# A change to a kernel

A Trainium2 kernel in raw Bass. Each change is traced through the code before it is run; then its result is given, and at the end why.

## The inputs

From the reference program:

~~~python
kernel_name = 'mk_prb_d1_jaxref_r8_114a4e'
~~~

The reference program's inputs, by name, type and shape:

~~~text
L0_attn_x: float32 [4, 512, 256]
L0_attn_wq: float32 [256, 2048]
L0_attn_w_down: float32 [256, 128]
L0_attn_w_up: float32 [128, 4096]
L0_attn_wo: float32 [2048, 256]
L0_ffn_gate_w: float32 [8, 256]
L0_ffn_w1: float32 [8, 256, 176]
L0_ffn_w2: float32 [8, 176, 256]
L0_ffn_w3: float32 [8, 256, 176]
L0_ffn_sw1: float32 [256, 176]
L0_ffn_sw2: float32 [176, 256]
L0_ffn_sw3: float32 [256, 176]
~~~

## The kernel

This version passes the check below. Parts that the changes do not touch are left out, as marked.

~~~python
from contextlib import ExitStack
import concourse.bass as bass
import numpy as np
from concourse import mybir
B, T, D = 4, 512, 256
H, DH, DL = 16, 128, 128
E, HID, TOP_K = 8, 176, 2
ROUTED_SCALE = 2.5
ROPE_BASE = 10000.0
EPS = 1e-5
SCALE = DH ** -0.5
P = 128
KD = D // P
NT = T // P
TT = B * NT
PAIRS = H // 2
HIDDEN = (E + 1) * HID
HTILES = -(-HIDDEN // P)
FPAIRS = -(-HTILES // 2)
SLOTS = H * B
# ... lines 21 to 33 stand in the diff
FCOLS = W13 + W2C
PART = [slice(0, W13), slice(W13, FCOLS)]
F32 = mybir.dt.float32
F32R = mybir.dt.float32r
BF16 = mybir.dt.bfloat16
U32 = mybir.dt.uint32
I32 = mybir.dt.int32
ALU = mybir.AluOpType
ACT = mybir.ActivationFunctionType
AX = mybir.AxisListType
# ... lines 44 to 52 left out
    return list(zip(edges, edges[1:]))
def moe_attention_kernel(nc, x_d, attn_d, ffn_d, wdown_d, gate_d, cos_d, sin_d, mask_d, ident_d,
                         iota_d, sel_d, out_d):
    with ExitStack() as ctx:
        def sb(name, shape, dt=F32):
            return ctx.enter_context(nc.sbuf_tensor(name, shape, dt))
        def ps(name, shape):
# ... lines 60 to 67 stand in the diff
        xn_lo = sb("xn_lo", [P, KD, B * T], F32R)
        ct_hi = sb("ct_hi", [P, B * T], F32R)
# ... lines 70 to 76 stand in the diff
        ident = sb("ident", [P, P])
        raw_a = sb("raw_a", [P, ATTN_COLS])
        raw_f = sb("raw_f", [P, FCOLS])
        split = sb("split", [P, W13], F32R)
        xs_hi = sb("xs_hi", [P, D], F32R)
        xs_lo = sb("xs_lo", [P, D], F32R)
        g_hi = sb("g_hi", [P, 2 * P], F32R)
# ... lines 84 to 87 left out
        m_hi = sb("m_hi", [P, 2, 2 * D], F32R)
        m_lo = sb("m_lo", [P, 2, 2 * D], F32R)
        qk_hi = sb("qk_hi", [P, 2, 2, T], F32R)
        qk_lo = sb("qk_lo", [P, 2, 2, T], F32R)
        swapped = sb("swapped", [P, 2, T])
        rot = sb("rot", [P, 2, T])
        probs = sb("probs", [P, 2, PROBS])
        pt_hi = sb("pt_hi", [P, PROBS], F32R)
        pt_lo = sb("pt_lo", [P, PROBS], F32R)
        u_hi = sb("u_hi", [P, T], F32R)
        u_lo = sb("u_lo", [P, T], F32R)
# ... lines 99 to 105 stand in the diff
        ysb = sb("ysb", [P, 2, D])
        bn = sb("bn", [P, NT, 6])
        mv = sb("mv", [P, TT, 2])
        std = sb("std", [P, TT])
        rstd = sb("rstd", [P, 3, TT])
        gate_r = sb("gate_r", [P, KD, E])
        gate = sb("gate", [P, KD, 2 * E], F32R)
        iota = sb("iota", [P, E])
        iota_e = sb("iota_e", [P, E])
        steps_r = sb("steps_r", [P, 2, E])
        steps_t = sb("steps_t", [P, 5, E])
        pick = sb("pick", [P, TOP_K, TT, E])
        best = sb("best", [P, TOP_K, TT])
        best_e = sb("best_e", [P, TT])
        topw = sb("topw", [P, TOP_K, TT])
        tsum = sb("tsum", [P, 2, TT])
        chosen = sb("chosen", [P, TT * E], BF16)
        before = sb("before", [P, P], BF16)
# ... lines 124 to 131 stand in the diff
        qk_bank = ps("qk_proj", [P, T])
        f_bank = ps("ffn", [P, T])
        out_bank = [ps(f"out_acc{i}", [P, 2, D]) for i in range(2)]
        ld_x, ld_const = [sem(f"ld_x{b}") for b in range(B)], sem("ld_const")
        ld_table, ld_a = sem("ld_table"), sem("ld_a")
        ld_raw, st_part = sem("ld_raw"), [sem(f"st_part{n}") for n in range(3)]
        ld_xs, st_y = [sem(f"ld_xs{i}") for i in range(2)], [sem(f"st_y{i}") for i in range(2)]
        ld_w13, ld_w2 = sem("ld_w13"), sem("ld_w2")
        st_zero, st_rows, ld_rows = sem("st_zero"), sem("st_rows"), [sem(f"ld_rows{g}") for g in range(GROUPS)]
        st_out = sem("st_out")
        stats, var_ok, std_ok = sem("stats"), sem("var_ok"), sem("std_ok")
        inv_step = sem("inv_step")
        xn_ok, xt_ok, xhi_ok, xlo_ok = sem("xn_ok"), sem("xt_ok"), sem("xhi_ok"), sem("xlo_ok")
        wd_hi_ok, wd_lo_ok = sem("wd_hi_ok"), sem("wd_lo_ok")
        ct_ok, cthi_ok, ctlo_ok = sem("ct_ok"), sem("cthi_ok"), sem("ctlo_ok")
        c_ok, chi_ok, clo_ok = sem("c_ok"), sem("chi_ok"), sem("clo_ok")
        logit_ok, lcopy_ok, lsum_ok, tanh_ok = sem("logit_ok"), sem("lcopy_ok"), sem("lsum_ok"), sem("tanh_ok")
# ... lines 149 to 154 stand in the diff
        sh_hi_ok, sh_lo_ok = sem("sh_hi_ok"), sem("sh_lo_ok")
        proj_ok, swap_ok = sem("proj_ok"), sem("swap_ok")
        cosm_ok, sinm_ok, rot_ok, rhi_ok, rlo_ok = ([sem(f"{n}_{x}") for x in "qk"] for n in (
            "cosm_ok", "sinm_ok", "rot_ok", "rhi_ok", "rlo_ok"))
        score_ok, max_ok, exp_ok, rsum_ok = sem("score_ok"), sem("max_ok"), sem("exp_ok"), sem("rsum_ok")
        pt_ok, pthi_ok, ptlo_ok = sem("pt_ok"), sem("pthi_ok"), sem("ptlo_ok")
        w_ok, uhi_ok, ulo_ok = sem("w_ok"), sem("uhi_ok"), sem("ulo_ok")
        d_ok, add_ok = sem("d_ok"), sem("add_ok")
        fx_ok, xshi_ok, xslo_ok = sem("fx_ok"), sem("xshi_ok"), sem("xslo_ok")
        hu_ok, th_ok, gated_ok, g_ok = sem("hu_ok"), sem("th_ok"), sem("gated_ok"), sem("g_ok")
        gt_ok, ghi_ok, glo_ok = sem("gt_ok"), sem("ghi_ok"), sem("glo_ok")
        y_ok, yev_ok, ysh_ok, yadd_ok = sem("y_ok"), sem("yev_ok"), sem("ysh_ok"), sem("yadd_ok")
        N_CONST, N_TABLE = 4, 3
# ... lines 168 to 182 stand in the diff
            return ap.bitcast(F32)
        def need(eng, semaphore, value):
            if value > 0:
                eng.wait_ge(semaphore, value)
        def flat(ap):
            return ap.rearrange("p t e -> p (t e)")
        def exists(m):
            return 0 <= m < SLOTS
        def where(m):
            return (m // 8) % 2, (m % 8) // 2, m % 2
        def prep(s):
            q, r = s // 8 + 1, s % 8
            return (q, r) if s >= 0 and q < PAIRS else (None, None)
        def ffn_tile(s):
            return s - F_AT - sum(g < s for g in GAPS) if F_AT <= s <= F_LAST and s not in GAPS else None
        def routed(f):
            return f - STILES if f is not None and f >= STILES else None
        def pro_batch(s):
            return s + LEAD + 1 if 0 <= s + LEAD + 1 < B else None
        LOGITS_AT, PICK_AT, PLACE_AT = -1, 0, 2
        RAW_DMAS = [0]
        for e in (E, *range(E)):
            RAW_DMAS.append(RAW_DMAS[-1] + 2 * len(cuts(e * HID, HID, 2 * P)))
            RAW_DMAS.append(RAW_DMAS[-1] + sum(len(cuts(e * HID + n, m, P)) for n, m in ((0, P), (P, HID - P))))
# ... lines 207 to 216 stand in the diff
        def late(m):
# ... lines 218 to 226 stand in the diff
            def expert_up(e):
                up = raw_f[:, 0:W13].rearrange("p (k w n) -> p k w n", k=KD, w=2)
                for a, z in cuts(e * HID, HID, 2 * P):
                    for w, base in enumerate((W1, W3)):
                        src = ffn_d[a // (2 * P)][:, base:base + 2 * D].rearrange("p (k n) -> p k n", k=KD)
                        at = a % (2 * P)
                        sp.dma_start(up[:, :, w, a - e * HID:z - e * HID],
                                     src[:, :, at:at + z - a]).then_inc(ld_raw, 16)
            def expert_down(e):
                for c in range(2):
                    first, rows = e * HID + c * P, min(P, HID - c * P)
                    for a, z in cuts(first, rows, P):
                        src = ffn_d[a // (2 * P)][a % P:a % P + z - a, W2 + a // P % 2 * D:W2 + a // P % 2 * D + D]
                        sp.dma_start(raw_f[a - first:z - first, W13 + c * D:W13 + c * D + D], src).then_inc(ld_raw, 16)
            for b in range(B):
                sp.dma_start(acc[:, NT * b:NT * b + NT, :],
# ... lines 243 to 248 left out
                    sp.dma_start(raw_a[:, :], attn_d[0]).then_inc(ld_a, 16)
            sp.dma_start(cos_t[:, :], cos_d).then_inc(ld_table, 16)
            sp.dma_start(sin_t[:, :], sin_d).then_inc(ld_table, 16)
            sp.dma_start(mask[:, :], mask_d).then_inc(ld_table, 16)
            sp.wait_ge(zero_ok, 3)
            expert_up(E)
            expert_down(E)
# ... lines 256 to 262 stand in the diff
                sp.wait_ge(m_ok, q)
                sp.dma_start(raw_a[:, :], attn_d[q]).then_inc(ld_a, 16)
            def expert_step(n):
                if n > 0:
                    to = ws_d[(n - 1) // 2].rearrange("p (a c) -> p a c", a=2)
                    c = PART[(n - 1) % 2]
                    sp.wait_ge(part_hi_ok, n)
# ... lines 270 to 277 left out
                        sp.wait_ge(st_part[n % 2 + 1], 16 * (n // 2))
                    (expert_up, expert_down)[n % 2](n // 2)
            def rows_in(t):
                if t >= RTILES:
                    return
                if t == 0:
# ... lines 284 to 289 stand in the diff
                if t >= RTILES:
                    return
                f = STILES + t
                if part == 0:
                    if t == 0:
                        sp.wait_ge(place_ok, 2)
                        sp.wait_ge(st_part[0], 16 * 2 * E)
                        sp.wait_ge(st_part[1], 16 * E)
                        sp.wait_ge(st_part[2], 16 * E)
                    owner_reg[0] = sp.value_load(owner[0:1, t:t + 1], min_val=0, max_val=E - 1)
                    sp.wait_ge(hu_ok, f)
                else:
                    sp.wait_ge(y_ok, f)
# ... lines 303 to 311 stand in the diff
                if s == -LEAD:
                    expert_step(0)
                for n in part_steps(s):
                    expert_step(n + 1)
                q, r = prep(s)
                if s == -1:
# ... lines 318 to 323 stand in the diff
                if f == STILES - 1:
                    rows_in(0)
                    rows_in(1)
                t = routed(f)
                if t is not None:
                    rows_in(t + 2)
# ... lines 330 to 337 stand in the diff
                sp.dma_start(out_d[b].rearrange("(i p) d -> p i d", p=P),
                             acc[:, NT * b:NT * b + NT, :]).then_inc(st_out, 16)
            sp.wait_ge(st_out, 16 * B)
        @block.tensor
        def _(pe):
            def product(out, pairs, start, stop, **kw):
# ... lines 344 to 350 left out
            def value_output(bank):
                for hp in range(2):
                    last = pe.matmul(bank[:, hp * D:hp * D + D], raw_a[:, WUV + hp * DL:WUV + hp * DL + DL],
                                     raw_a[:, WO + hp * D:WO + hp * D + D], start=True, stop=True)
                last.then_inc(m_ok, 1)
            def x_rows(b, k, bank):
                for i in range(NT):
                    pe.wait_ge(xn_ok, NT * b + i + 1)
                    last = pe.transpose(bank[:, i * P:i * P + P], xn[:, NT * b + i, k * P:k * P + P], ident[:, :])
# ... lines 360 to 372 left out
            def logits(b):
                for i in range(NT):
                    t = b * T + i * P
                    c = (NT * b + i) * 2 * E
                    for j, (a, k) in enumerate((a, k) for a in (xn_hi, xn_lo) for k in range(KD)):
# ... lines 378 to 380 left out
            def ranks():
                pe.wait_ge(chosen_ok, 1)
                pe.wait_ge(add_ok, 2)
                pe.matmul(rank_bank[:, 0:TT * E], before[:, :], chosen[:, :], start=True, stop=True)
                pe.matmul(rank_bank[:, TT * E:2 * TT * E], ones[:, :], chosen[:, :], start=True,
# ... lines 386 to 391 left out
            def project(m, which):
# ... lines 393 to 400 left out
                if which == 0:
                    if m == 0:
                        pe.wait_ge(xlo_ok, KD)
                    need(pe, swap_ok, 2 * m)
                    need(pe, cosm_ok[1], m)
# ... lines 406 to 416 left out
            def scores(m, i):
# ... lines 418 to 424 left out
                need(pe, exp_ok, 4 * m + k - 1)
# ... lines 426 to 429 left out
            def transposes(m, j):
# ... lines 431 to 436 left out
                if late(m) and (j or late(m - 1)):
                    if not late(m - 1) and j == 1:
                        pe.wait_ge(yev_ok, RTILES)
                    pe.wait_ge(ptlo_ok, 4 * m + j - 1)
                else:
                    need(pe, ptlo_ok, 4 * m + j)
# ... lines 443 to 447 left out
            def weighted(m, j):
                if not exists(m):
                    return
                if j == 0:
                    need(pe, ulo_ok, m)
                if m == 0:
                    pe.wait_ge(clo_ok, B)
                pe.wait_ge(ptlo_ok, 4 * m + j + 1)
# ... lines 456 to 460 left out
            def head_output(m, h):
# ... lines 462 to 464 left out
                if h == 0:
                    pe.wait_ge(ulo_ok, m + 1)
                    pe.wait_ge(m_lo_ok, m // 8 + 1)
                    if m % 8 == 3 and m // 8 + 1 < PAIRS:
# ... lines 469 to 474 left out
                need(pe, add_ok, NT * (m - 1) + 2 * h + 2)
                c = slice(hp * D, hp * D + D)
                for n in range(2):
                    t = slice((2 * h + n) * P, (2 * h + n + 1) * P)
                    last = product(out_bank[h][:, n, :], [((u_hi[:, t], u_lo[:, t]), (m_hi[:, par, c], m_lo[:, par, c]))],
                                   n == 0, n == 1, skip_group_check=True)
                last.then_inc(d_ok, 1)
            def bank_free(f):
                if f <= STILES:
                    need(pe, ysh_ok, f)
                else:
                    pe.wait_ge(yev_ok, f - STILES)
            def sorted_rows(f):
                t = routed(f)
                if t is None:
                    return
                bank_free(f)
                pe.wait_ge(ld_xs[t % 2], 16 * (t // 2 + 1))
                for k in range(KD):
                    last = pe.transpose(f_bank[:, k * P:k * P + P], xs[:, t % 2, k * P:k * P + P], ident[:, :])
                last.then_inc(fx_ok, 1)
            def hidden(f):
                if f is None:
                    return
                t = routed(f)
                if t is None:
# ... lines 501 to 512 left out
            def hidden_rows(f):
                if f is None:
# ... lines 515 to 519 left out
            def expert_output(f):
                if f is None:
                    return
                t = routed(f)
                pe.wait_ge(glo_ok, f + 1)
                if t is not None:
                    pe.wait_ge(ld_w2, 16 * (t + 1))
                w = [(wt[:, 0, W13 + c * D:W13 + c * D + D], wt[:, 1, W13 + c * D:W13 + c * D + D]) for c in range(2)]
                x = [(g_hi[:, c * P:c * P + P], g_lo[:, c * P:c * P + P]) for c in range(2)]
                product(f_bank[:, 0:D], list(zip(x, w)), True, True).then_inc(y_ok, 1)
            def batch_rows(s):
                b = pro_batch(s)
                if b is None:
# ... lines 533 to 536 left out
            def batch_latents(s):
                b = pro_batch(s)
                if b is None:
# ... lines 540 to 542 left out
                need(pe, ctlo_ok, b)
# ... lines 544 to 546 left out
            for s in range(-LEAD, SLOTS):
                f = ffn_tile(s)
# ... lines 549 to 561 left out
                if s > -LEAD:
# ... lines 563 to 572 left out
                if s == -LEAD:
# ... lines 574 to 581 left out
        def _(ac):
            def m_parts(p_count, parity, bank):
                ac.wait_ge(m_ok, p_count)
# ... lines 585 to 606 left out
            std_of(1, slice(NT, TT))
            def batch_latents(b):
                if b is None:
# ... lines 610 to 612 left out
            def copy_logits():
                ac.wait_ge(logit_ok, B)
                ac.activation(flat(logit), logit_bank[:, 0:TT * 2 * E], ACT.Copy).then_inc(lcopy_ok, 1)
# ... lines 616 to 623 left out
            def expert_parts(n):
                ac.wait_ge(ld_raw, 16 * RAW_DMAS[n + 1])
                need(ac, st_part[0], 16 * n)
                c = PART[n % 2]
                ac.activation(split[:, 0:c.stop - c.start], raw_f[:, c], ACT.Copy).then_inc(part_hi_ok, 1)
            def swap(m, which):
# ... lines 630 to 632 left out
                need(ac, rot_ok[which], m)
# ... lines 634 to 637 left out
            def rot_parts(m, which):
# ... lines 639 to 641 left out
                need(ac, score_ok, 4 * (m - 1))
                ac.activation(qk_hi[:, m % 2, which, :], rot[:, which, :], ACT.Copy).then_inc(rhi_ok[which], 1)
            def exps(m, i):
# ... lines 645 to 648 left out
                if k == 0:
                    need(ac, pt_ok, 4 * (m - 1))
                    need(ac, rsum_ok, m - 3)
# ... lines 652 to 663 left out
            def u_parts(m):
                if not exists(m):
                    return
                need(ac, d_ok, 2 * m)
                ac.wait_ge(w_ok, 4 * (m + 1))
                ac.activation(u_hi[:, :], u_bank[:, :], ACT.Copy).then_inc(uhi_ok, 1)
            def sorted_parts(f):
                t = routed(f)
                if t is None:
                    return
                need(ac, hu_ok, f)
                ac.wait_ge(fx_ok, t + 1)
                ac.activation(xs_hi[:, :], f_bank[:, 0:D], ACT.Copy).then_inc(xshi_ok, 1)
            def tanh(f):
                if f is None:
                    return
                need(ac, gated_ok, f)
                ac.wait_ge(hu_ok, f + 1)
                ac.activation(th[:, :], f_bank[:, 0:HID], ACT.Tanh, scale=0.5).then_inc(th_ok, 1)
            def g_parts(f):
                if f is None:
                    return
                need(ac, y_ok, f)
                ac.wait_ge(gt_ok, f + 1)
                ac.activation(g_hi[:, :], f_bank[:, 0:2 * P], ACT.Copy).then_inc(ghi_ok, 1)
            def result(f):
                t = routed(f)
                if t is None:
                    return
                need(ac, st_y[t % 2], 16 * (t // 2))
                ac.wait_ge(y_ok, f + 1)
                ac.activation(ysb[:, t % 2, :], f_bank[:, 0:D], ACT.Copy).then_inc(yev_ok, 1)
            def weights(s):
                q, r = prep(s)
                if r == 2:
                    need(ac, proj_ok, 16 * (q - 1))
                    ac.wait_ge(ld_a, 16 * (q + 1))
                    ac.activation(wa_hi[:, q % 2, :], raw_a[:, 0:WUV], ACT.Copy).then_inc(wa_hi_ok, 1)
                if r == 3:
                    need(ac, d_ok, 16 * (q - 1))
                    m_parts(q + 1, q % 2, out_bank[0][:, :, :].rearrange("p n d -> p (n d)"))
            for s in range(-LEAD, SLOTS):
                f, b, b1 = ffn_tile(s), pro_batch(s), pro_batch(s - 1)
                result(ffn_tile(s - 1))
# ... lines 708 to 719 left out
                if s > -LEAD:
# ... lines 721 to 730 left out
                if s == -LEAD:
                    shared_parts()
                    batch_latents(b1)
                if s == LOGITS_AT:
                    copy_logits()
                if b is not None:
                    x_high(b, 0, u_bank)
                    x_high(b, 1, pt_bank)
        @block.gpsimd
# ... lines 740 to 746 stand in the diff
            pool.wait_ge(ld_const, 16 * N_CONST)
            pool.tensor_scalar(iota_e[:, :], iota[:, :], 1.0, -float(E), ALU.mult, ALU.add).then_inc(const_ok, 1)
            for n in range(2):
                pool.tensor_scalar(steps_r[:, n, :], iota[:, :], float(P), float(n * E * P), ALU.mult,
                                   ALU.add).then_inc(const_ok, 1)
            for n in range(5):
                pool.tensor_scalar(steps_t[:, n, :], iota[:, :], 1.0, float(n * E), ALU.mult,
                                   ALU.add).then_inc(const_ok, 1)
# ... lines 755 to 765 left out
            def sin_product(m, which):
# ... lines 767 to 771 left out
                pool.tensor_tensor(swapped[:, which, :], swapped[:, which, :], sin_t[:, :],
                                   ALU.mult).then_inc(sinm_ok[which], 1)
            def rotate(m, which):
# ... lines 775 to 778 left out
                pool.tensor_tensor(rot[:, which, :], rot[:, which, :], swapped[:, which, :],
                                   ALU.add).then_inc(rot_ok[which], 1)
            def rot_parts(m, which):
                if not exists(m):
                    return
                pool.wait_ge(rhi_ok[which], m + 1)
                pool.tensor_tensor(qk_lo[:, m % 2, which, :], rot[:, which, :], f32(qk_hi[:, m % 2, which, :]),
                                   ALU.subtract).then_inc(rlo_ok[which], 1)
            def scatter(n):
                k, t = divmod(n, TT)
# ... lines 789 to 808 stand in the diff
                rotate(s + 3, 1)
                rot_parts(s + 3, 0)
                rot_parts(s + 3, 1)
                sin_product(s + 4, 0)
                if s == -LEAD:
                    shared_parts()
                if r == 2:
# ... lines 816 to 823 stand in the diff
        def _(ve):
            steps = {"route": 0, "inv": 0, "adds": 0, "shared": 0, "back": 0}
            def step(ins):
                steps["route"] += 1
                ins.then_inc(route_step, 1)
                ve.wait_ge(route_step, steps["route"])
            def variance(b):
                ve.wait_ge(ld_x[b], 16)
                need(ve, inv_step, b)
                for i in range(NT):
                    last = ve.bn_stats(bn[:, i, :], acc[:, NT * b + i, :])
                last.then_inc(stats, 1)
                ve.wait_ge(stats, b + 1)
                for i in range(NT):
                    last = ve.bn_aggr(mv[:, NT * b + i, :], bn[:, i, :])
                last.then_inc(inv_step, 1)
            def guarded(n, t, b):
                ve.wait_ge(inv_step, b)
                ve.tensor_scalar(rstd[:, 0, t], mv[:, t, 1], EPS, None, ALU.add).then_inc(var_ok, 1)
            def inverse_std(n, t):
                v, r, m = (rstd[:, k, t] for k in range(3))
                ve.wait_ge(std_ok, n + 1)
                step(ve.reciprocal(r, std[:, t]))
                step(ve.tensor_tensor(m, v, r, ALU.mult))
                step(ve.tensor_tensor(m, m, r, ALU.mult))
                step(ve.tensor_scalar(m, m, -0.5, 1.5, ALU.mult, ALU.add))
# ... lines 850 to 856 stand in the diff
                ve.tensor_tensor(xn_lo[:, k, b * T:b * T + T], bank[:, :],
                                 f32(xn_hi[:, k, b * T:b * T + T]), ALU.subtract).then_inc(xlo_ok, 1)
            def latent_low(b, bank):
                ve.wait_ge(cthi_ok, b + 1)
                ve.tensor_tensor(ct_lo[:, b * T:b * T + T], bank,
                                 f32(ct_hi[:, b * T:b * T + T]), ALU.subtract).then_inc(ctlo_ok, 1)
# ... lines 863 to 883 left out
            guarded(1, slice(NT, TT), B)
            m_parts(1, 0, f_bank[:, :])
            inverse_std(1, slice(NT, TT))
            normalised(1)
            def batch_latents(b):
                if b is None:
                    return
# ... lines 891 to 896 stand in the diff
            all_t = [P, TT, E]
            numbers = iota_e[:, :].unsqueeze(1).to_broadcast(all_t)
            def route_scores():
                ve.wait_ge(tanh_ok, 1)
                ve.wait_ge(const_ok, 3 + 1 + 2 + 5)
                step(ve.tensor_scalar(score[:, :, :], score[:, :, :], 0.5, 0.5, ALU.mult, ALU.add))
            def route_best(k):
                of = (score, work)[k]
                step(ve.tensor_reduce(best[:, k, :], of[:, :, :], AX.X, ALU.max))
                step(ve.tensor_tensor(pick[:, k, :, :], of[:, :, :],
                                      best[:, k, :].unsqueeze(2).to_broadcast(all_t), ALU.is_equal))
                step(ve.tensor_tensor(pick[:, k, :, :], pick[:, k, :, :], numbers, ALU.mult))
            def route_pick(k):
                step(ve.tensor_reduce(best_e[:, :], pick[:, k, :, :], AX.X, ALU.min))
                step(ve.tensor_tensor(pick[:, k, :, :], numbers, best_e[:, :].unsqueeze(2).to_broadcast(all_t),
                                      ALU.is_equal))
                if k == 0:
                    step(ve.scalar_tensor_tensor(out=work[:, :, :], in0=pick[:, 0, :, :], scalar=-4.0,
                                                 in1=score[:, :, :], op0=ALU.mult, op1=ALU.add))
                else:
                    ve.tensor_tensor(chosen[:, :].rearrange("p (t e) -> p t e", e=E), pick[:, 0, :, :],
                                     pick[:, 1, :, :], ALU.add).then_inc(chosen_ok, 1)
            def route_weights():
                step(ve.tensor_tensor(tsum[:, 0, :], best[:, 0, :], best[:, 1, :], ALU.add))
                step(ve.tensor_scalar(tsum[:, 0, :], tsum[:, 0, :], 1e-20, None, ALU.add))
                step(ve.reciprocal(tsum[:, 1, :], tsum[:, 0, :]))
                for k in range(TOP_K):
                    last = ve.scalar_tensor_tensor(out=topw[:, k, :], in0=best[:, k, :], scalar=0.5 * ROUTED_SCALE,
                                                   in1=tsum[:, 1, :], op0=ALU.mult, op1=ALU.mult)
                step(last)
            def copy_ranks():
                ve.wait_ge(rank_ok, 1)
                ve.tensor_copy(ranks_of, rank_bank[:, 0:2 * TT * E]).then_inc(rcopy_ok, 1)
            rank = ranks_of[:, 0:TT * E].rearrange("p (t e) -> p t e", e=E)
            count = ranks_of[:, TT * E:].rearrange("p (t e) -> p t e", e=E)
            ends = tiles_of[:, 1, E:2 * E]
            def place_counts():
                ve.wait_ge(rcopy_ok, 1)
                step(ve.tensor_copy(scan[:, 0, TT + 1:2 * TT, :], count[:, 0:TT - 1, :]))
                for n, d in enumerate((1, 2, 4, 8)):
                    step(ve.tensor_tensor(scan[:, (n + 1) % 2, TT:2 * TT, :], scan[:, n % 2, TT:2 * TT, :],
                                          scan[:, n % 2, TT - d:2 * TT - d, :], ALU.add))
            def place_tiles():
                step(ve.tensor_tensor(best_e[:, 0:E], scan[:, 0, 2 * TT - 1, :], count[:, TT - 1, :], ALU.add))
                ve.tensor_tensor(score[:, :, :], scan[:, 0, TT:2 * TT, :], rank, ALU.add)
                step(ve.tensor_tensor(work[:, :, :], best_e[:, 0:E].unsqueeze(1).to_broadcast(all_t),
                                      flat(steps_r[:, :, :]).unsqueeze(2).to_broadcast(all_t), ALU.is_gt))
                step(ve.tensor_reduce(tiles_of[:, 0, E:2 * E], work[:, :, :].rearrange("p t e -> p e t"), AX.X, ALU.add))
            def place_starts():
                for to, of, d in ((1, 0, 1), (2, 1, 2), (1, 2, 4)):
                    step(ve.tensor_tensor(tiles_of[:, to, E:2 * E], tiles_of[:, of, E:2 * E],
                                          tiles_of[:, of, E - d:2 * E - d], ALU.add))
                step(ve.tensor_tensor(tiles_of[:, 2, E:2 * E], ends, tiles_of[:, 0, E:2 * E], ALU.subtract))
                step(ve.scalar_tensor_tensor(out=work[:, :, :],
                                             in0=tiles_of[:, 2, E:2 * E].unsqueeze(1).to_broadcast(all_t),
                                             scalar=float(P), in1=score[:, :, :], op0=ALU.mult, op1=ALU.add))
            def place_rows():
                for k in range(TOP_K):
                    last = ve.tensor_tensor(pick[:, k, :, :], pick[:, k, :, :], work[:, :, :], ALU.mult)
                step(last)
                for k in range(TOP_K):
                    last = ve.tensor_reduce(tsum[:, k, :], pick[:, k, :, :], AX.X, ALU.add)
                step(last)
                ve.tensor_copy(place[:, :, :], tsum[:, :, :]).then_inc(place_ok, 1)
            def place_owners():
# ... lines 962 to 969 stand in the diff
                ve.wait_ge(swap_ok, 2 * m + which + 1)
                need(ve, rlo_ok[which], m)
                ve.tensor_tensor(rot[:, which, :], qk_bank[:, :], cos_t[:, :], ALU.mult).then_inc(cosm_ok[which], 1)
            def rotate(m, which):
                if not exists(m):
                    return
                ve.wait_ge(cosm_ok[which], m + 1)
                ve.wait_ge(sinm_ok[which], m + 1)
                ve.tensor_tensor(rot[:, which, :], rot[:, which, :], swapped[:, which, :],
                                 ALU.add).then_inc(rot_ok[which], 1)
            def row_max(m, i):
# ... lines 981 to 985 left out
                ve.tensor_tensor_reduce(a, a, mask[:, T - n:T], -SCALE, 3e38, ALU.add, ALU.min,
# ... lines 987 to 992 left out
            def pt_parts(m, j):
# ... lines 994 to 998 left out
                ve.tensor_tensor(pt_lo[:, c], turn_bank(m, j)[:, 0:n], f32(pt_hi[:, c]), ALU.subtract).then_inc(ptlo_ok, 1)
            def u_parts(m):
                if not exists(m):
                    return
                if m == 0:
                    ve.wait_ge(st_zero, 16 * 3)
                ve.wait_ge(uhi_ok, m + 1)
                ve.tensor_tensor(u_lo[:, :], u_bank[:, :], f32(u_hi[:, :]), ALU.subtract).then_inc(ulo_ok, 1)
            def add_head(m, h):
# ... lines 1008 to 1012 left out
                need(ve, add_ok, steps["adds"] - 2)
                need(ve, ysh_ok, steps["shared"])
                need(ve, yadd_ok, steps["back"])
                for n in range(2):
                    i = 2 * h + n
                    a = acc[:, NT * b + i, :]
                    ve.scalar_tensor_tensor(out=a, in0=out_bank[h][:, n, :], scalar=rsum[:, m % 4, i:i + 1], in1=a,
                                            op0=ALU.mult, op1=ALU.add).then_inc(add_ok, 1)
# ... lines 1021 to 1026 left out
            def sorted_parts(f):
                t = routed(f)
                if t is None:
                    return
                ve.wait_ge(xshi_ok, t + 1)
                ve.tensor_tensor(xs_lo[:, :], f_bank[:, 0:D], f32(xs_hi[:, :]), ALU.subtract).then_inc(xslo_ok, 1)
            def gate_h(f):
                if f is None:
                    return
                ve.wait_ge(th_ok, f + 1)
                need(ve, g_ok, f)
                ve.scalar_tensor_tensor(out=gated[:, :], in0=th[:, :], scalar=1.0, in1=f_bank[:, 0:HID],
                                        op0=ALU.add, op1=ALU.mult).then_inc(gated_ok, 1)
            def gate_up(f):
                if f is None:
                    return
                ve.wait_ge(gated_ok, f + 1)
                need(ve, gt_ok, f)
                ve.tensor_tensor(g[:, 0:HID], gated[:, :], f_bank[:, HID:UP], ALU.mult).then_inc(g_ok, 1)
            def g_parts(f):
                if f is None:
# ... lines 1048 to 1050 left out
            def add_shared(f):
                if f is None or routed(f) is not None:
                    return
                ve.wait_ge(y_ok, f + 1)
                need(ve, add_ok, steps["adds"])
                a = acc[:, f, :]
                ve.scalar_tensor_tensor(out=a, in0=f_bank[:, 0:D], scalar=0.5, in1=a, op0=ALU.mult,
                                        op1=ALU.add).then_inc(ysh_ok, 1)
                steps["shared"] += 1
            def add_routed(g):
                ve.wait_ge(ld_rows[g], 16 * PER_GROUP)
                need(ve, add_ok, steps["adds"])
# ... lines 1063 to 1069 stand in the diff
                                                op0=ALU.mult, op1=ALU.add).then_inc(yadd_ok, 1)
                steps["back"] += PER_GROUP
            def add_group(s, at):
                if (s, at) in ADDS:
                    add_routed(ADDS[s, at])
            for s in range(-LEAD, SLOTS + 1):
                f, b, b1 = ffn_tile(s), pro_batch(s), pro_batch(s - 1)
# ... lines 1077 to 1079 left out
                add_shared(ffn_tile(s - 1))
# ... lines 1081 to 1092 left out
                if s == PLACE_AT:
                    place_counts()
                    place_tiles()
                if s == PLACE_AT + 1:
                    place_starts()
                    place_rows()
                if s == PLACE_AT + 2:
# ... lines 1100 to 1109 left out
                if s > -LEAD:
# ... lines 1111 to 1115 left out
                if s == PICK_AT + 1:
                    copy_ranks()
                invert_sums(s + 1)
                row_max(s + 2, 1)
                g_parts(f)
                pt_parts(s + 1, 1)
                add_head(s, 0)
# ... lines 1123 to 1128 stand in the diff
                    x_low(b, 0, u_bank)
                    x_low(b, 1, pt_bank)
                    if b + 1 < B:
                        normalised(b + 1)
                add_group(s, END)
def _pairs_of_heads(wq, w_up, wo):
    halves = np.concatenate([np.arange(0, DH, 2), np.arange(1, DH, 2)])
    blob = np.zeros((PAIRS, P, ATTN_COLS), wq.dtype)
    q = wq.reshape(KD, P, PAIRS, 2, DH)[..., halves]
    blob[:, :, WQ:WK] = q.transpose(2, 1, 0, 3, 4).reshape(PAIRS, P, -1)
    kv = w_up.reshape(DL, PAIRS, 2, 2, DH)
    blob[:, :, WK:WUV] = kv[:, :, :, 0, :][..., halves].transpose(1, 0, 2, 3).reshape(PAIRS, P, -1)
    blob[:, :, WUV:WO] = kv[:, :, :, 1, :].transpose(1, 3, 2, 0).reshape(PAIRS, P, -1)
    blob[:, :, WO:] = wo.reshape(PAIRS, 2, DH, D).transpose(0, 2, 1, 3).reshape(PAIRS, P, -1)
    return blob
def _pairs_of_hidden(w1, w3, w2, sw1, sw3, sw2):
    n = FPAIRS * 2 * P
    up = np.zeros((2, D, n), w1.dtype)
    down = np.zeros((n, D), w1.dtype)
    for e in range(E + 1):
        at = slice(e * HID, (e + 1) * HID)
        up[0, :, at], up[1, :, at], down[at] = (w1[e], w3[e], w2[e]) if e < E else (sw1, sw3, sw2)
    blob = np.zeros((FPAIRS, P, FFN_COLS), w1.dtype)
    u = up.reshape(2, KD, P, FPAIRS, 2 * P).transpose(3, 2, 0, 1, 4)
    blob[:, :, W1:W2] = u.reshape(FPAIRS, P, -1)
    blob[:, :, W2:] = down.reshape(FPAIRS, 2, P, D).transpose(0, 2, 1, 3).reshape(FPAIRS, P, -1)
    return blob
def _constants():
# ... lines 1157 to 1160 left out
    mask = np.zeros((P, T), np.float32)
    mask[:, T - P:] = np.where(np.arange(P)[:, None] >= np.arange(P)[None, :], 0.0, -BIG)
    iota = np.tile(np.arange(E, dtype=np.float32), (P, 1))
    owner = np.arange(FPAIRS * 2 * P) // HID
    chosen = (owner[None, :] == np.arange(E + 1)[:, None])
# ... lines 1166 to 1168 left out
    return {"cos": cos, "sin": sin, "mask": mask, "ident": np.eye(P, dtype=np.float32),
            "iota": iota, "sel": np.ascontiguousarray(sel)}
def kernel(**inputs):
    import concourse.bacc as _bacc
    from concourse.bass_utils import run_bass_kernel_spmd as _run
    a = {name: np.asarray(value) for name, value in inputs.items()}
# ... lines 1175 to 1184 left out
    aps = {name: nc.dram_tensor(f"in_{name}", v.shape, mybir.dt.from_np(v.dtype), kind="ExternalInput").ap()
           for name, v in ins.items()}
    out = nc.dram_tensor("out", (B, T, D), F32, kind="ExternalOutput").ap()
    moe_attention_kernel(nc, aps["x"], aps["attn"], aps["ffn"], aps["wdown"], aps["gate"], aps["cos"],
                         aps["sin"], aps["mask"], aps["ident"], aps["iota"], aps["sel"], out)
    r = _run(nc, [{f"in_{name}": v for name, v in ins.items()}], core_ids=[0])
    return r.results[0]["out"]
~~~

## The check

Each version is built for the chip and then run in the instruction-level simulator with its race detector on. The run must end, and the outputs must be finite and agree with the reference within bounds. A version can fail by a data race, a semaphore race, a deadlock, NaN or inf, wrong values, a read of memory that it has not written, or a refusal by the build. The simulator fills memory that was never written with NaN and refuses most reads of bytes that still belong to an earlier tile.

## Change 1, to the kernel above

~~~diff
--- before.py
+++ after.py
@@ -21,13 +21,14 @@
 LEAD = 4
 CPARTS = 3
 BIG = 1e30
+DX = D + 1
 GROUPS = TT // 2
 PER_GROUP = 2 * TOP_K
 RTILES = (TOP_K * B * T + E * (P - 1)) // P
 STILES = TT
 FTILES = STILES + RTILES
 F_AT = -3
-GAPS = (STILES - 3,)
+GAPS = (STILES - 3, STILES - 2)
 F_LAST = F_AT + FTILES - 1 + len(GAPS)
 UP = 2 * HID
 W13, W2C = KD * UP, 2 * D
@@ -60,8 +61,8 @@
             return ctx.enter_context(nc.psum_tensor(name, shape, F32))
         def sem(name):
             return ctx.enter_context(nc.semaphore(name))
-        xs_d = nc.dram_tensor("xs_sorted", (RTILES * P, D), F32).ap()
-        ys_d = nc.dram_tensor("ys_sorted", (RTILES * P, D), F32).ap()
+        xs_d = nc.dram_tensor("xs_sorted", (RTILES * P, DX), F32).ap()
+        ys_d = nc.dram_tensor("ys_tokens", (1 + TOP_K * TT * P, D), F32).ap()
         ws_d = nc.dram_tensor("expert_parts", (E, P, 2 * FCOLS), F32).ap()
         acc = sb("acc", [P, TT, D])
         xn_hi = sb("xn_hi", [P, KD, B * T], F32R)
@@ -70,7 +71,7 @@
         ct_lo = sb("ct_lo", [P, B * T], F32R)
         c_hi = sb("c_hi", [P, TT, DL], F32R)
         c_lo = sb("c_lo", [P, TT, DL], F32R)
-        xn = sb("xn", [P, TT, D])
+        xn = sb("xn", [P, TT, DX])
         cos_t = sb("cos_t", [P, T])
         sin_t = sb("sin_t", [P, T])
         mask = sb("mask", [P, T])
@@ -99,7 +100,7 @@
         nbias = sb("nbias", [P, 2, NT])
         sums = sb("sums", [P, 4, NT])
         rsum = sb("rsum", [P, 4, NT])
-        xs = sb("xs", [P, 2, D])
+        xs = sb("xs", [P, 2, DX])
         th = sb("th", [P, HID])
         gated = sb("gated", [P, HID])
         g = sb("g", [P, 2 * P])
@@ -124,8 +125,9 @@
         ones = sb("ones", [P, P], BF16)
         tiles_of = sb("tiles_of", [P, 3, 2 * E])
         place = sb("place", [P, TOP_K, TT], I32)
-        owner_f = sb("owner_f", [P, 40])
         owner = sb("owner", [P, 40], I32)
+        first_id = sb("first_id", [P, 1])
+        home = sb("home", [P, 2], I32)
         s_bank = [ps(f"scores{i}", [P, T]) for i in range(2)]
         pt_bank = ps("probs_t", [P, T])
         u_bank = ps("u_acc", [P, T])
@@ -149,6 +151,7 @@
         route_step, chosen_ok, rank_ok, rcopy_ok, place_ok = (sem("route_step"), sem("chosen_ok"), sem("rank_ok"),
                                                               sem("rcopy_ok"), sem("place_ok"))
         const_ok, zero_ok = sem("const_ok"), sem("zero_ok")
+        ids_ok, ids2_ok, home_ok = sem("ids_ok"), sem("ids2_ok"), sem("home_ok")
         wa_hi_ok, wa_lo_ok = sem("wa_hi_ok"), sem("wa_lo_ok")
         m_ok, m_hi_ok, m_lo_ok = sem("m_ok"), sem("m_hi_ok"), sem("m_lo_ok")
         part_hi_ok, part_lo_ok = sem("part_hi_ok"), sem("part_lo_ok")
@@ -168,15 +171,16 @@
         wd_hi = m_hi[:, 1, 0:D].rearrange("p (k n) -> p k n", k=KD)
         wd_lo = m_lo[:, 1, 0:D].rearrange("p (k n) -> p k n", k=KD)
         wd_r = probs[:, 1, 0:D].rearrange("p (k n) -> p k n", k=KD)
-        scan = xs[:, :, :].rearrange("p a d -> p (a d)").rearrange("p (a t e) -> p a t e", a=2, e=E)
+        scan = xs[:, :, :].rearrange("p a d -> p (a d)")[:, 0:2 * 2 * TT * E].rearrange("p (a t e) -> p a t e", a=2, e=E)
         route_m = ysb[:, :, :].rearrange("p a d -> p (a d)")
         logit = route_m[:, 0:2 * TT * E].rearrange("p (t e) -> p t e", t=TT)
         score, work = (route_m[:, n * TT * E:(n + 1) * TT * E].rearrange("p (t e) -> p t e", t=TT) for n in (2, 3))
         ranks_of = route_m[:, 0:2 * TT * E]
         latent_bank = rank_bank = out_bank[0][:, :, :].rearrange("p n d -> p (n d)")
         logit_bank = out_bank[1][:, :, :].rearrange("p n d -> p (n d)")
-        zeros = u_lo[:, 0:D].bitcast(F32)
+        zeros = u_lo[:, 0:DX].bitcast(F32)
         route_t = route_m[:, 0:40 * E].rearrange("p (t e) -> p t e", e=E)
+        owner_f = route_m[:, 40 * E:40 * E + 40]
         back = [raw_f[:, n * D:n * D + D] for n in range(4)] + [raw_a[:, n * D:n * D + D] for n in range(6)] + [
             wt[:, n // 4, n % 4 * D:n % 4 * D + D].bitcast(F32) for n in range(6)]
         def f32(ap):
@@ -207,10 +211,11 @@
         RAW_DMAS = RAW_DMAS[2:]
         def part_steps(s):
             return (s + 3,) if 0 <= s + 3 < 2 * E else ()
+        SCATTERS = {at: 3 for at in range(PLACE_AT + 1, PLACE_AT + 11)} | {PLACE_AT + 11: 2}
         def scatter_steps(s):
-            n = 4 * (s - PLACE_AT - 1)
-            return range(n, n + 4) if 0 <= n < TOP_K * TT else ()
-        GATHERS = {54: 2, 55: 2, 56: 2, 57: 2, 58: 2, 59: 2, 60: 2, 61: 7, 62: 7, 63: 4}
+            n = sum(m for at, m in SCATTERS.items() if at < s)
+            return range(n, n + SCATTERS.get(s, 0))
+        BACK = {F_LAST + 3: (0, 1), F_LAST + 4: (2, 3), F_LAST + 5: (4, 5), F_LAST + 6: (6, 7)}
         EARLY, MIDDLE, END = range(3)
         ADDS = {(61, EARLY): 0, (61, MIDDLE): 1, (61, END): 2, (62, EARLY): 3, (62, MIDDLE): 4, (62, END): 5,
                 (63, MIDDLE): 6, (63, END): 7}
@@ -218,9 +223,8 @@
             return m > F_LAST + 1
         def turn_bank(m, j):
             return f_bank if late(m) and j % 2 else pt_bank
-        def gather_steps(s):
-            n = sum(m for at, m in GATHERS.items() if at < s)
-            return range(n, n + GATHERS.get(s, 0))
+        def back_steps(s):
+            return BACK.get(s, ())
         block = ctx.enter_context(nc.Block())
         @block.sync
         def _(sp):
@@ -256,7 +260,7 @@
             def zero_rows(n):
                 third = RTILES // 3
                 sp.dma_start(xs_d.rearrange("(t p) d -> p t d", p=P)[:, n * third:(n + 1) * third, :],
-                             zeros.unsqueeze(1).to_broadcast([P, third, D])).then_inc(st_zero, 16)
+                             zeros.unsqueeze(1).to_broadcast([P, third, DX])).then_inc(st_zero, 16)
             def attn_weights(q):
                 sp.wait_ge(wa_hi_ok, q)
                 sp.wait_ge(wa_lo_ok, q)
@@ -284,6 +288,7 @@
                     sp.wait_ge(st_rows, 16 * TOP_K * TT)
                 if t >= 2:
                     sp.wait_ge(fx_ok, t - 1)
+                    sp.wait_ge(home_ok, t - 1)
                 sp.dma_start(xs[:, t % 2, :], xs_d[t * P:(t + 1) * P, :]).then_inc(ld_xs[t % 2], 16)
             owner_reg = [None]
             def weights_in(t, part):
@@ -303,9 +308,17 @@
                 src = ws_d[bass.ds(owner_reg[0], 1)].rearrange("o p (a c) -> p (o a) c", a=2)
                 c = slice(0, W13) if part == 0 else slice(W13, FCOLS)
                 sp.dma_start(f32(wt[:, :, c]), src[:, :, c]).then_inc((ld_w13, ld_w2)[part], 16)
-            def result_out(t):
-                sp.wait_ge(yev_ok, t + 1)
-                sp.dma_start(ys_d[t * P:(t + 1) * P, :], ysb[:, t % 2, :]).then_inc(st_y[t % 2], 16)
+            def results_in(g):
+                if g == 0:
+                    for i in range(2):
+                        sp.wait_ge(st_y[i], 16 * len(range(i, RTILES, 2)))
+                    sp.wait_ge(m_ok, PAIRS)
+                    sp.wait_ge(y_ok, FTILES)
+                rows = [ys_d[1 + k * TT * P:][2 * g * P:2 * (g + 1) * P].rearrange("(i p) d -> i p d", p=P)
+                        for k in range(TOP_K)]
+                for i in range(2):
+                    sp.dma_start(xn[:, 2 * g + i, 0:D], rows[0][i]).then_inc(ld_rows[g], 16)
+                    sp.dma_start(back[2 * g + i], rows[1][i]).then_inc(ld_rows[g], 16)
             for s in range(-LEAD, SLOTS):
                 if s in (-4, -3, -2):
                     zero_rows(s + 4)
@@ -318,6 +331,9 @@
                     attn_weights(1)
                 if r == 5 and q + 1 < PAIRS:
                     attn_weights(q + 1)
+                for g in back_steps(s):
+                    sp.wait_ge(ulo_ok, s)
+                    results_in(g)
                 f = ffn_tile(s)
                 if f is None:
                     continue
@@ -330,8 +346,6 @@
                 if f >= STILES - 1:
                     weights_in(f + 1 - STILES, 0)
                     weights_in(f + 1 - STILES, 1)
-                if t is not None:
-                    result_out(t)
             for b in range(B):
                 sp.wait_ge(add_ok, NT * (SLOTS - 8 + 2 * b + 2))
                 sp.wait_ge(yadd_ok, (b + 1) * NT * TOP_K)
@@ -740,7 +754,7 @@
         def _(pool):
             pool.memset(raw_f[:, W13 + D:FCOLS], 0.0).then_inc(zero_ok, 1)
             pool.memset(g[:, :], 0.0).then_inc(zero_ok, 1)
-            pool.memset(u_lo[:, 0:D].bitcast(U32), 0).then_inc(zero_ok, 1)
+            pool.memset(u_lo[:, 0:DX].bitcast(U32), 0).then_inc(zero_ok, 1)
             pool.memset(scan[:, :, 0:TT + 1, :], 0.0).then_inc(const_ok, 1)
             pool.memset(tiles_of[:, :, 0:E], 0.0).then_inc(const_ok, 1)
             pool.memset(ones[:, :], 1.0).then_inc(const_ok, 1)
@@ -789,20 +803,31 @@
                 if n == 0:
                     pool.wait_ge(place_ok, 1)
                     pool.wait_ge(st_zero, 16 * 3)
+                    pool.wait_ge(ids_ok, 1)
+                if n == TT:
+                    pool.wait_ge(st_rows, 16 * TT)
+                    pool.tensor_scalar(xn[:, :, D:DX], xn[:, :, D:DX], 1.0, float(TT * P), ALU.mult,
+                                       ALU.add).then_inc(ids2_ok, 1)
+                    pool.wait_ge(ids2_ok, 1)
                 pool.indirect_dma_start(out=xs_d, out_offset=bass.IndirectOffsetOnAxis(ap=place[:, k, t:t + 1], axis=0),
                                         in_=xn[:, t, :], in_offset=None).then_inc(st_rows, 16)
-            def gather(n, head, j):
-                t, k = divmod(n, TOP_K)
-                if n == 0:
-                    for i in range(2):
-                        pool.wait_ge(st_y[i], 16 * len(range(i, RTILES, 2)))
-                    pool.wait_ge(m_ok, PAIRS)
-                    pool.wait_ge(y_ok, FTILES)
-                if head > SLOTS - LEAD:
-                    pool.wait_ge(ptlo_ok, 4 * head + 1 + 4 * j // GATHERS[head])
-                pool.indirect_dma_start(out=xn[:, t, :] if k == 0 else back[t], out_offset=None, in_=ys_d,
-                                        in_offset=bass.IndirectOffsetOnAxis(ap=place[:, k, t:t + 1], axis=0)
-                                        ).then_inc(ld_rows[n // PER_GROUP], 16)
+            def result_home(f):
+                t = routed(f)
+                if t is None:
+                    return
+                pool.wait_ge(home_ok, t + 1)
+                pool.wait_ge(yev_ok, t + 1)
+                need(pool, st_y[(t + 1) % 2], 16 * ((t + 1) // 2))
+                pool.indirect_dma_start(out=ys_d,
+                                        out_offset=bass.IndirectOffsetOnAxis(ap=home[:, t % 2:t % 2 + 1], axis=0),
+                                        in_=ysb[:, t % 2, :], in_offset=None).then_inc(st_y[t % 2], 16)
+            def row_homes(f):
+                t = routed(f)
+                if t is None:
+                    return
+                pool.wait_ge(ld_xs[t % 2], 16 * (t // 2 + 1))
+                need(pool, st_y[t % 2], 16 * (t // 2))
+                pool.tensor_copy(home[:, t % 2:t % 2 + 1], xs[:, t % 2, D:DX]).then_inc(home_ok, 1)
             for s in range(-LEAD, SLOTS):
                 q, r = prep(s)
                 sin_product(s + 3, 1)
@@ -816,8 +841,8 @@
                     weights_low(q)
                 for n in scatter_steps(s):
                     scatter(n)
-                for j, n in enumerate(gather_steps(s)):
-                    gather(n, s, j)
+                result_home(ffn_tile(s - 1))
+                row_homes(ffn_tile(s))
                 if s == -LEAD + 1:
                     pool.tensor_scalar(before[:, :], mask[:, T - P:T], -1.0, None, ALU.is_lt).then_inc(const_ok, 1)
         @block.vector
@@ -850,7 +875,7 @@
                 step(ve.tensor_tensor(v, m, r, ALU.mult))
             def normalised(b):
                 for t in range(NT * b, NT * b + NT):
-                    ve.tensor_scalar(xn[:, t, :], acc[:, t, :], mv[:, t, 0:1],
+                    ve.tensor_scalar(xn[:, t, 0:D], acc[:, t, :], mv[:, t, 0:1],
                                      rstd[:, 0, t:t + 1], ALU.subtract, ALU.mult).then_inc(xn_ok, 1)
             def x_low(b, k, bank):
                 ve.wait_ge(xhi_ok, KD * b + k + 1)
@@ -891,6 +916,13 @@
                 latent_low(b, latent_bank)
                 latent_rows(b, u_bank)
             ve.wait_ge(ld_table, 16 * N_TABLE)
+            def row_ids():
+                below = route_m[:, 0:P]
+                ve.wait_ge(const_ok, 3 + 1 + 2 + 5)
+                step(ve.tensor_scalar(below, mask[:, T - P:T], -1.0, None, ALU.is_ge))
+                step(ve.tensor_reduce(first_id[:, :], below, AX.X, ALU.add))
+                ve.tensor_scalar(xn[:, :, D], steps_r[:, :, :].rearrange("p n e -> p (n e)"), first_id[:, 0:1],
+                                 None, ALU.add).then_inc(ids_ok, 1)
             def route_sums():
                 ve.wait_ge(lcopy_ok, 1)
                 ve.tensor_tensor(score[:, :, :], logit[:, :, 0:E], logit[:, :, E:2 * E], ALU.add).then_inc(lsum_ok, 1)
@@ -962,8 +994,8 @@
                 all_o = [P, 40, E]
                 step(ve.tensor_tensor(route_t, flat(steps_t[:, :, :]).unsqueeze(2).to_broadcast(all_o),
                                       ends.unsqueeze(1).to_broadcast(all_o), ALU.is_ge))
-                step(ve.tensor_reduce(owner_f[:, :], route_t, AX.X, ALU.add))
-                ve.tensor_scalar(owner[:, :], owner_f[:, :], float(E - 1), None, ALU.min).then_inc(place_ok, 1)
+                step(ve.tensor_reduce(owner_f, route_t, AX.X, ALU.add))
+                ve.tensor_scalar(owner[:, :], owner_f, float(E - 1), None, ALU.min).then_inc(place_ok, 1)
             def cos_product(m, which):
                 if not exists(m):
                     return
@@ -1063,7 +1095,7 @@
                 for k in range(TOP_K):
                     for i in range(2):
                         t = 2 * g + i
-                        of = xn[:, t, :] if k == 0 else back[t]
+                        of = xn[:, t, 0:D] if k == 0 else back[t]
                         if k == 1:
                             ve.wait_ge(yadd_ok, steps["back"] + i + 1)
                         ve.scalar_tensor_tensor(out=acc[:, t, :], in0=of, scalar=topw[:, k, t:t + 1], in1=acc[:, t, :],
@@ -1123,6 +1155,8 @@
                 cos_product(s + 4, 0)
                 if s == -LEAD:
                     batch_latents(b1)
+                if s == LOGITS_AT - 1:
+                    row_ids()
                 if s == LOGITS_AT:
                     route_sums()
                 if b is not None:
~~~

### Trace

1. The diff in order.
 - `DX = D + 1` (257); `GAPS` gains slot 14.
 - `xs_d`, `xn` and `xs` are widened to DX; `ys_d` becomes 1+4096 rows in token order.
 - `owner_f` moves into `route_m`; `first_id`, `home` and three semaphores are new.
 - `scan`, `zeros` and `zero_rows` are resized.
 - `SCATTERS` is three per slot; `BACK` replaces `GATHERS`.
 - `rows_in` also waits `home_ok`; `result_out` leaves sync; `results_in` is added.
 - Pool gets the id bump, `result_home` and `row_homes`; `gather` goes.
 - Vector gets `row_ids`, an `xn[:, t, 0:D]` write and the narrowed read in `add_routed`.

2. Slots. RTILES = (4096+1016)//128 = 39 and FTILES = 55, so F_LAST = -3+54+2 = 53. Tile 15 sits at slot 12, tile 16 at slot 15 and tile 54 at slot 53. `None` from a gap returns through `routed(None)` in the new functions. `late(m)` moves to m > 54, in step with F_LAST. For m = 55 the tensor queue waits `yev_ok` 39, which the scalar `result` raises for slot 53's tile.

3. Scatter counts. Slots 3 to 12 give 30 and slot 13 gives 2: 32 = TOP_K*TT. At slot 3 n = 0,1,2; at slot 8 n = 15,16,17; at slot 13 n = 30,31. Sync at slot 12 waits `st_rows` 512 inside `rows_in(0)`, so it stands until Pool finishes slot 13. Is anything for Pool at slot 13 issued by sync later? `expert_step(16)` comes earlier in slot 12. `attn_weights(3)` at slot 13 feeds `weights` at slot 18. Tile 16 starts at slot 15. No cycle shows.

4. Ids. `steps_r` flattened holds 128·t for t = 0..15. The mask's last 128 columns are 0 where p >= j and -1e30 elsewhere, so `is_ge -1.0` and a sum give p+1. The column is 128t+p+1, at most 2048; the bump gives at most 4096, inside 4097 rows. All are exact in fp32. Padding rows keep zero from `zero_rows`, so they go to row 0, which `results_in` skips with `1 + k * TT * P`.

5. Does `below` in `route_m[:, 0:P]` collide with `logit`? `row_ids` runs at slot -2 and both its reads of scratch end behind `step` waits. `x_low(3, ...)` follows on the vector queue in the same slot. The logits for batch 3 use `xn_lo`, so `logit_ok` B comes after it, and `copy_logits` waits for that. The exact wait ahead of `logits` is left out, but the operand needs that data. `mask` is behind `ld_table`, `steps_r` behind `const_ok` 11 (3+1+2+5, raised in order on one queue).

6. Id column accesses. The scatter's first trip waits `ids_ok`. At n = 16 Pool waits `st_rows` 256, the full total of the 16 scatters issued, so none still reads the old ids; then `ids2_ok` fences the write before the next DMA. Transposes read columns 0..255 only, and `normalised` writes 0:D.

7. Scratch views. `scan` needs 4·16·8 = 512 of 514 columns of `xs`. `owner_f` lies at 320..359, beside `route_t` 0..319 and over `score`; `score` was last read in `place_starts` at slot 3, before `place_owners` at slot 4. The reduce is closed by `step`. The scalar write to `ysb` tile 0 follows `y_ok`, which needs weights that sync loads only after `place_ok` 2. That closes the overlap.

8. `home`. t = 0: Pool waits `ld_xs[0]` 16, copies fp32 to int32, raises `home_ok` 1; next slot `result_home` waits `home_ok` 1 and `yev_ok` 1. t = 2: the copy waits `st_y[0]` 16, so DMA 0 has finished reading `home[:, 0:1]`. `rows_in(2)` waits `fx_ok` 1 and `home_ok` 1, so both readers of `xs[:, 0]` are done. t = 38: `st_y[0]` 304 = 19 DMAs (0..36), correct. The operands are SBUF only, legal for GpSimd.

9. Many padding tokens write row 0. Can two DMAs overlap there? `need(pool, st_y[(t + 1) % 2], 16 * ((t + 1) // 2))`: t = 1 waits st_y[0] 16; t = 2 waits st_y[1] 16; t = 3 waits st_y[0] 32. Each DMA follows the previous one's completion. Within one DMA the Trainium skill's DMA page says a repeated row keeps one writer's data; row 0 is never read, and the 4096 real rows are unique.

10. Ring of waits: Pool slot s needs `yev_ok` for tile t-1, scalar's first work in slot s, from tensor slot s-1; and `ld_xs` t, issued by sync at tile t-2 after `home_ok` t-1 from Pool slot s-2. Scalar's `ysb` rewrite waits `st_y` of t-2. Every arrow points back in slots.

11. `results_in`. At slot 56 sync waits `ulo_ok` 56, st_y 320 and 304 (20 and 19 DMAs), `m_ok` 8 and `y_ok` 55. Groups (0,1) to (6,7) over slots 56..59 give four DMAs each, matching 16*PER_GROUP = 64. Adds begin at slot 61. All 16 `back` entries are used once.

12. Removing `gather` moves the `raw_a` writes from Pool to sync. Who orders Pool's `weights_low(7)` read, at slot 50, before them? No `wa_lo_ok` 8 wait is in `results_in`. The tensor engine's projection for head 56 needs those weights and precedes its last expert output, so `y_ok` 55 implies them; its own wait line is left out. `st_y` also comes from Pool after that work, behind the `home_ok` waits in `result_home`. `raw_f` reads are behind the `st_part` waits sync made earlier, `wt` reads behind `y_ok` 55, and `xn` scatter reads behind `st_rows` 512 on the same queue.

13. Space: +64 for `xn`, +8 for `xs`, +12 for `first_id` and `home`, -160 for `owner_f`: no growth. `u_lo` has 512 columns, so 257 for `zeros` fits, and the memset covers the same 257 before `zero_ok` 3.

14. Values: `add_routed` reads token-ordered rows with `topw[:, k, t]`; row 1+2048k+128t+p holds choice k of that token, as required.

15. No printed line yields a fault. The riskiest access is the shared row 0 of `ys_d`, closed across DMAs by the `st_y[(t + 1) % 2]` wait; next is the `raw_a` reuse, closed through `y_ok` 55. The forecast is that the version will pass, with residual doubt over the omitted waits.

Verdict before the run: it passes the check (chance of passing: 82 in 100).

### Result

The version passed the check.

## Why change 1 passed

A near version failed with a data race:

~~~text
RaceCondition: Single-core race (core 0)
WRITE(ys_tokens) without proper synchronization with prior op WRITE(ys_tokens) that updates st_y1 to 288, but this WRITE only waited on st_y1 >= 272. Both are SDMA packets (numbered per (queue, engine) ring, over the whole run, in the order their producers registered them): prior is packets on SWDGE queue 0 (qPoolDynamic) engines 8,9,10,11,12,13,14,15 (#67 on engine 0); current is packets on SWDGE queue 0 (qPoolDynamic) engines 0,1,2,3,4,5,6,7,8,9,10,11,12,13,14,15 (#68 on engine 0): the two DMAs spray these bytes over their engines differently (or the simulator does not know which engine move [cut]
[cut]
~~~

From that version to this one:

~~~diff
--- before.py
+++ after.py
@@ -818,4 +818,5 @@
                 pool.wait_ge(home_ok, t + 1)
                 pool.wait_ge(yev_ok, t + 1)
+                need(pool, st_y[(t + 1) % 2], 16 * ((t + 1) // 2))
                 pool.indirect_dma_start(out=ys_d,
                                         out_offset=bass.IndirectOffsetOnAxis(ap=home[:, t % 2:t % 2 + 1], axis=0),
~~~

Each routed tile's scatter writes `ys_d` rows named by `home`. Padding rows of `xs_d` come from `zero_rows` with id 0, so padded tiles all write row 0, while real ids run from 1 to 4096. That shared row is the weak place: two scatters without a wait between them write the same bytes.

The line that holds is `need(pool, st_y[(t + 1) % 2], 16 * ((t + 1) // 2))`: tile t waits for the full count of tile t-1.

The near version lacks exactly that line. Its message names two writes of `ys_tokens`: one raising `st_y1` to 288, and a later one that had waited only for 272. 288 is the 18th DMA on `st_y[1]`, tile 35. Pool's 272 is what `row_homes` leaves, 16 * (35 // 2). The later write is likely tile 36; the added line makes it wait for 16 * (37 // 2) = 288.

The deciding rule is the DMA skill page's: two DMAs through one engine or queue are not ordered, and a wait on the first one's completion semaphore orders them. The message reports the missing wait and gives a narrower reason: on one queue the two DMAs spray these bytes over their engines differently, or the simulator does not know the engines. `results_in` skips row 0, so its contents are harmless, yet the checker rejects the unordered writes. A chip run of either version: not run.

The trace in hindsight. Step 9 decided it: it asked about row 0 and computed the waits for t = 1, 2, 3 as 16, 16, 32, which recount correctly.

A false step: step 10, "Every arrow points back in slots". Pool's `result_home` in slot s waits for `yev_ok` from scalar's `result(ffn_tile(s - 1))`, which stands in the same slot s. It closes because that call is scalar's first in the slot. Step 5's "both its reads of scratch" is a harmless miscount: `below` is written once and read once, and each of the two is closed by `step`.

Steps 5, 10 and 12 rest partly on left-out lines: the wait ahead of `logits`, the tensor queue's slot order, and the projection's wait before `y_ok` 55. The pass settles in the simulator the doubts about `raw_a` reuse and the sync stall at slot 12.

To carry over. When a change scatters DMAs to rows taken from data, look for a dump row that padding in several transfers shares, and check that each transfer waits for the full completion count of the one before it, even on the same queue.
